# A change to a kernel

A Trainium2 kernel in raw Bass. Each change is traced through the code before it is run; then its result is given, and at the end why.

## The inputs

From the reference program:

~~~python
kernel_name = 'mk_adj_preln_d1_adj_512_a08dc8'
_drawn_inputs = setup_inputs
def setup_inputs(seed: int = 0):
    np.random.seed(seed)
    _w = jnp.asarray
    def _rec_inputs():
        import jax
        import jax.numpy as jnp
        _gk = jax.random.key(seed)
        x = -0.0002928 + 1 * jax.random.normal(jax.random.fold_in(_gk, 1), (8, 2048, 512), jnp.float32)
        _a = jax.random.bernoulli(jax.random.fold_in(_gk, 2), 0.00195312, (8, 2048, 2048))
        _a = jnp.logical_or(_a, jnp.swapaxes(_a, -1, -2))
        _a = jnp.logical_or(_a, jnp.eye(2048, dtype=bool))
        adj = _a.astype(jnp.int32)
        return x, adj
    x, adj = _rec_inputs()
    def _L0_gnn_setup():
        import jax, jax.numpy as jnp
        import numpy as np
        NEG_SLOPE = 0.2
        key = jax.random.key(seed)
        k1, k2, k3, k4, k5 = jax.random.split(key, 5)
        B, N, H = (8, 1024, 512)
        node_features = jax.random.normal(k1, (B, N, H), dtype=jnp.float32)
        adjacency_matrix = jax.random.randint(k2, (B, N, N), 0, 2, dtype=jnp.int32)
        scale = 1.0 / np.sqrt(2 * H)
        attn_w_src = jax.random.uniform(k3, (H,), jnp.float32, -scale, scale)
        attn_w_dst = jax.random.uniform(k4, (H,), jnp.float32, -scale, scale)
        attn_b = jax.random.uniform(k5, (1,), jnp.float32, -scale, scale)
        return {'node_features': node_features, 'adjacency_matrix': adjacency_matrix, 'attn_w_src': attn_w_src, 'attn_w_dst': attn_w_dst, 'attn_b': attn_b}
    _L0_gnn_all = _L0_gnn_setup()
    _L0_gnn_in = {k: v for k, v in _L0_gnn_all.items() if k in ('attn_w_src', 'attn_w_dst', 'attn_b', )}
    del _L0_gnn_all
    return {
        "x": x,
        "adj": adj,
        "L0_gnn_attn_w_src": _L0_gnn_in["attn_w_src"],
        "L0_gnn_attn_w_dst": _L0_gnn_in["attn_w_dst"],
        "L0_gnn_attn_b": _L0_gnn_in["attn_b"],
    }
def setup_inputs(seed=0):
    import zlib
    import numpy as np
    out = dict(_drawn_inputs(seed))
    spreads = {}
    factors = {}
    for name, (base, spread) in spreads.items():
        noise = np.random.default_rng([zlib.crc32(name.encode()), seed]).standard_normal(out[name].shape)
        drawn = base * np.exp(spread * noise) if base else spread * noise
        out[name] = jnp.asarray(drawn.astype(out[name].dtype))
    for name, factor in factors.items():
        out[name] = (out[name] * factor).astype(out[name].dtype)
    return out
~~~

## The kernel

This version passes the check below. Parts that the changes do not touch are left out, as marked.

~~~python
from contextlib import ExitStack
import concourse.bass as bass
from concourse import mybir
F32 = mybir.dt.float32
F16 = mybir.dt.float16
BF16 = mybir.dt.bfloat16
I32 = mybir.dt.int32
ALU = mybir.AluOpType
ACT = mybir.ActivationFunctionType
AX = mybir.AxisListType
P = 128
SLOPE = 0.2
STEEP = 1.0 - SLOPE
EPS = 1e-5
P_SCALE = 4096.0
H_SCALE = 512.0
TINY = 2.0 ** -60
ROW_SCALE = 2.0 ** -65
LOWEST = -3.0e38
class Batch:
    def __init__(self, index, units, tiles, quarters, rows, slot, first=False, last=False):
        self.index, self.units, self.tiles, self.quarters, self.rows = index, units, tiles, quarters, rows
        self.slot = slot
        self.first = first
        self.last = last
def gnn_layer(nc, x, adj, w_src, w_dst, attn_b, out):
    B, N, H = x.shape
    T = N // P
    WIDE = 4
    Q = T // WIDE
    I = WIDE * P
    STEPS = Q * T
    MAIN = 460
    REST = H - MAIN
    HC = H + 2
    AHEAD = 2
# ... lines 37 to 39 left out
    row_scratch = nc.dram_tensor("row_scratch", [B, 2 * T * P], F32, kind="Internal").ap()
    HALVES = 2
    PER_QUARTER = 6
    NORM_STEP = [T * (t // PER_QUARTER) + 1 + 2 * (t % PER_QUARTER) for t in range(T)]
    SUM_STEP = [s + 3 if s % T < T - 5 else s + 5 for s in NORM_STEP]
    ROWS_STEP = SUM_STEP[-1] + 2
    D_MIN_STEP = (Q - 1) * T
    MASK_STEP = [[q * T + 3 * k for k in range(WIDE)] for q in range(Q)]
    TOP_STEP = [[[s + 1 + h for h in range(HALVES)] for s in MASK_STEP[q]] for q in range(Q)]
    MASK_STEP[Q - 1][0] = D_MIN_STEP - 2
    GATE_STEP = [TOP_STEP[q][WIDE - 1][HALVES - 1] for q in range(Q)]
    nc.disable_value_cache = True
    with ExitStack() as ctx:
        def sb(name, shape, dt):
            return ctx.enter_context(nc.sbuf_tensor(name, shape, dt))
        def ps(name, shape, dt):
            return ctx.enter_context(nc.psum_tensor(name, shape, dt))
        def sem(name):
            return ctx.enter_context(nc.semaphore(name))
# ... lines 59 to 61 left out
        h_hi = sb("h_hi", [P, 2, T, HC], F16)
        h_lo = sb("h_lo", [P, 2, T, HC], F16)
# ... lines 64 to 66 left out
        h_full = sb("h_full", [P, 2, H], F32)
        prod = sb("prod", [P, 2, H], F32)
        prod_junk = sb("prod_junk", [P, 2, H], BF16)
        max_junk = sb("max_junk", [P, N], BF16)
# ... lines 71 to 74 left out
        d_row = sb("d_row", [P, N], F32)
        s_row = sb("s_row", [P, 2, I], F32)
        w_src_b = sb("w_src_b", [P, H], F32)
        w_dst_b = sb("w_dst_b", [P, H], F32)
        bias_b = sb("bias_b", [P, 1], F32)
        bias_steep = sb("bias_steep", [P, 1], F32)
        ident_f = sb("ident_f", [P, P], F32)
        ident_b = sb("ident_b", [P, P], BF16)
        ident_i = sb("ident_i", [P, P], I32)
        stats = sb("stats", [P, 2, 6], F32)
        mean_var = sb("mean_var", [P, 2, 2], F32)
        var_eps = sb("var_eps", [P, 1], F32)
        minus_half = sb("minus_half", [P, 1], F32)
        rstd = sb("rstd", [P, 2], F32)
        shift = sb("shift", [P, 2], F32)
        mean_rstd = sb("mean_rstd", [P, 1], F32)
        dots = sb("dots", [P, 2 * T], F32)
# ... lines 92 to 111 left out
        acc = ps("acc", [P, WIDE, 512], F32)
# ... lines 113 to 115 left out
        weights_loaded = sem("weights_loaded")
        adj_loaded = [sem(f"adj_loaded{i}") for i in range(2)]
        x_norm_loaded = [sem(f"x_norm_loaded{i}") for i in range(4)]
        x_res_loaded = [sem(f"x_res_loaded{i}") for i in range(WIDE)]
        stored = [sem(f"stored{i}") for i in range(WIDE)]
        rows_written = sem("rows_written")
        d_row_loaded = sem("d_row_loaded")
        s_row_loaded = [sem(f"s_row_loaded{i}") for i in range(2)]
        const_step = sem("const_step")
        consts_ready = sem("consts_ready")
        bias_scaled = sem("bias_scaled")
        stats_raw = sem("stats_raw")
        stats_ready = sem("stats_ready")
# ... lines 129 to 131 left out
        shift_ready = sem("shift_ready")
        h_full_ready = sem("h_full_ready")
        h_hi_ready = sem("h_hi_ready")
        h_lo_ready = sem("h_lo_ready")
        prod_ready = sem("prod_ready")
        dot_ready = sem("dot_ready")
        rows_turned = sem("rows_turned")
        rows_ready = sem("rows_ready")
        d_min_ready = sem("d_min_ready")
        lift_raw_ready = sem("lift_raw_ready")
        lift_ready = sem("lift_ready")
        s_steep_ready = sem("s_steep_ready")
        d_steep_ready = sem("d_steep_ready")
# ... lines 145 to 147 left out
        part_ready = sem("part_ready")
# ... lines 149 to 168 left out
        x_added = [sem(f"x_added{w}") for w in range(WIDE)]
        def known_below(n, limit):
            return isinstance(n, int) and n < limit
        def batch_at(n):
            return Batch(n, STEPS * n, T * n, Q * n, N * n, n % 2, n == 0, n == B - 1)
        def over_batches(eng, body):
            with eng.Fori(0, B // 2 - 1) as pair:
                held = [eng.snap(pair * (2 * c)) for c in (1, STEPS, T, Q, N)]
                b0, b1, b2 = (Batch(*(h + c * k for h, c in zip(held, (1, STEPS, T, Q, N))), k % 2)
                              for k in range(3))
                body(b0, b1)
                body(b1, b2)
            body(batch_at(B - 2), batch_at(B - 1))
            body(batch_at(B - 1), None)
        first = batch_at(0)
        block = ctx.enter_context(nc.Block())
        def norm_products(eng, nb, t):
            n = nb.tiles + t
            eng.wait_ge(h_full_ready, n + 1)
            for v, w in enumerate((w_dst_b, w_src_b)):
                if not known_below(n, 1):
                    eng.wait_ge(dot_ready, 2 * n - 1 + v)
                eng.tensor_tensor(prod[:, v, :], h_full[:, t % 2, :], w[:, :], ALU.mult).then_inc(prod_ready, 1)
        def norm_low(eng, nb, t):
            eng.wait_ge(h_hi_ready, nb.tiles + t + 1)
            eng.tensor_tensor(h_lo[:, nb.slot, t, 0:H], h_full[:, t % 2, :], h_hi[:, nb.slot, t, 0:H],
                              ALU.subtract).then_inc(h_lo_ready, 1)
        @block.sync
        def _(sp):
            def load_x_norm(b, i):
                if not (b.first and i < 4):
                    sp.wait_ge(h_full_ready, b.tiles + i - 3)
                sp.dma_start(x_norm[:, i % 4, :], x_rows[bass.ds(b.rows + P * i, P), :]) \
                    .then_inc(x_norm_loaded[i % 4], 16)
            def load_adj(b, i):
                if not (b.first and i < 2):
                    sp.wait_ge(mask_ready, b.tiles + i - 1)
                sp.dma_start(adj_int[:, i % 2, :], adj_rows[bass.ds(b.rows + P * i, P), :]) \
                    .then_inc(adj_loaded[i % 2], 16)
            def wait_result(g, w):
                if w % 2 == 0:
                    sp.wait_ge(acc_read[w], g + 2)
                else:
                    sp.wait_ge(x_added[w], g + 1)
                sp.wait_ge(rest_added, g + 2)
            def load_x_res(b, q):
                for w in range(WIDE):
                    if not (b.first and q == 0):
                        wait_result(b.quarters + q - 1, w)
                    sp.dma_start(x_res[:, w, :], x_rows[bass.ds(b.rows + I * q + P * w, P), :]) \
                        .then_inc(x_res_loaded[w], 16)
            def store(b, q):
                for w in range(WIDE):
                    wait_result(b.quarters + q, w)
                    sp.dma_start(out_rows[bass.ds(b.rows + I * q + P * w, P), :], out_sb[:, w, :]) \
                        .then_inc(stored[w], 16)
            def write_rows(nb):
                sp.wait_ge(rows_ready, nb.index + 1)
                sp.dma_start(row_scratch[bass.ds(nb.index, 1), :].rearrange("a (r p) -> (a r) p", p=P), rows_sb[:, :]) \
                    .then_inc(rows_written, 16)
            def load_d_row(nb):
                sp.wait_ge(d_top_ready, nb.quarters)
                sp.wait_ge(rows_written, 16 * (nb.index + 1))
                sp.dma_start(d_row[:, :], row_scratch[bass.ds(nb.index, 1), 0:N].partition_broadcast(P)) \
                    .then_inc(d_row_loaded, 16)
            def load_s_row(b, q):
                if not (b.first and q == 0):
                    sp.wait_ge(score_ready, b.units + T * (q - 1) + 1)
                sp.wait_ge(rows_written, 16 * (b.index + 1))
                sp.dma_start(s_row[:, q % 2, :],
                             row_scratch[bass.ds(b.index, 1), N + I * q:N + I * (q + 1)].partition_broadcast(P)) \
                    .then_inc(s_row_loaded[q % 2], 16)
            sp.dma_start(w_src_b[:, :], w_src.rearrange("(a h) -> a h", a=1).partition_broadcast(P)) \
                .then_inc(weights_loaded, 16)
            sp.dma_start(w_dst_b[:, :], w_dst.rearrange("(a h) -> a h", a=1).partition_broadcast(P)) \
                .then_inc(weights_loaded, 16)
            sp.dma_start(bias_b[:, :], attn_b.rearrange("(a h) -> a h", a=1).partition_broadcast(P)) \
                .then_inc(weights_loaded, 16)
            for t in range(T):
                load_x_norm(first, t)
                if t == 4:
                    load_adj(first, 0)
                    load_adj(first, 1)
            load_adj(first, 2)
            load_adj(first, 3)
            write_rows(first)
            load_d_row(first)
            load_s_row(first, 0)
            for i in range(T, T + 4):
                load_x_norm(first, i)
            for i in range(WIDE, WIDE + 2):
                load_adj(first, i)
            load_x_res(first, 0)
            def steps(b, after):
                for s in range(STEPS):
                    q = s // T
                    for p in range(Q):
                        for k in range(WIDE):
                            i = WIDE * (p + 1) + k + 2
                            if s == MASK_STEP[p][k] and (i < T or after):
                                load_adj(b, i)
                    if s % T == 1 and q > 0:
                        store(b, q - 1)
                        load_x_res(b, q)
                    for t in range(T):
                        if s == NORM_STEP[t] + 2 and after and (t + 4 < T or not after.last):
                            load_x_norm(after, t + 4)
                    if s == ROWS_STEP and after:
                        write_rows(after)
                        load_d_row(after)
                    if s == q * T + 10 and q < Q - 1:
                        load_s_row(b, q + 1)
                    if s == (Q - 1) * T + 10 and after:
                        load_s_row(after, 0)
                store(b, Q - 1)
                if after:
                    load_x_res(after, 0)
# ... lines 286 to 289 left out
        def _(pool):
            nc.gpsimd.memset(ident_f[:, :], 0.0).then_inc(const_step, 1)
            nc.gpsimd.memset(minus_half[:, :], -0.5).then_inc(consts_ready, 1)
            nc.gpsimd.memset(row_mul[:, :], STEEP).then_inc(const_step, 1)
            pool.wait_ge(const_step, 2)
            nc.gpsimd.memset(row_mul[0:T, :], ROW_SCALE).then_inc(consts_ready, 1)
            nc.gpsimd.affine_select(out=ident_f[:, :], in_=ident_f[:, :], compare_op=ALU.not_equal, fill=1.0,
                                    base=0, pattern=[[-1, P]], channel_multiplier=1).then_inc(const_step, 1)
            pool.wait_ge(const_step, 3)
            nc.gpsimd.tensor_copy(ident_b[:, :], ident_f[:, :]).then_inc(consts_ready, 1)
            nc.gpsimd.tensor_copy(ident_i[:, :], ident_f[:, :]).then_inc(consts_ready, 1)
            nc.gpsimd.memset(h_hi[:, :, :, H:HC], H_SCALE).then_inc(consts_ready, 1)
            pool.wait_ge(weights_loaded, 48)
            pool.nop(nofuse=True)
            nc.gpsimd.tensor_scalar(bias_steep[:, :], bias_b[:, :], STEEP, None, ALU.mult).then_inc(bias_scaled, 1)
            pool.wait_ge(bias_scaled, 1)
            nc.gpsimd.tensor_copy(row_add[:, :], bias_steep[0:2 * T, :]).then_inc(bias_scaled, 1)
            pool.wait_ge(bias_scaled, 2)
            nc.gpsimd.memset(row_add[0:T, :], 0.0).then_inc(consts_ready, 1)
            pool.wait_ge(consts_ready, 6)
            def norm_scalars(nb, t):
                n = nb.tiles + t
                pool.wait_ge(stats_ready, n + 1)
                pool.nop(nofuse=True)
                nc.gpsimd.tensor_scalar(var_eps[:, :], mean_var[:, t % 2, 1:2], EPS, H_SCALE ** -2,
                                        ALU.add, ALU.mult).then_inc(var_ready, 1)
                if not known_below(n, 2):
                    pool.wait_ge(h_full_ready, n - 1)
                pool.wait_ge(var_ready, n + 1)
                nc.gpsimd.tensor_tensor(rstd[:, t % 2:t % 2 + 1], var_eps[:, :], minus_half[:, :],
                                        ALU.pow).then_inc(rstd_ready, 1)
                pool.wait_ge(rstd_ready, n + 1)
                nc.gpsimd.tensor_tensor(mean_rstd[:, :], mean_var[:, t % 2, 0:1], rstd[:, t % 2:t % 2 + 1],
                                        ALU.mult).then_inc(mean_rstd_ready, 1)
                pool.wait_ge(mean_rstd_ready, n + 1)
                pool.nop(nofuse=True)
                nc.gpsimd.tensor_scalar(shift[:, t % 2:t % 2 + 1], mean_rstd[:, :], -1.0, None,
                                        ALU.mult).then_inc(shift_ready, 1)
            def batch_scalars(nb):
                pool.wait_ge(d_min_ready, nb.index + 1)
                pool.nop(nofuse=True)
                nc.gpsimd.tensor_scalar(lift_raw[:, :], d_min[:, :], -SLOPE / ROW_SCALE, 1.0,
                                        ALU.mult, ALU.add).then_inc(lift_raw_ready, 1)
                if not nb.first:
                    pool.wait_ge(gate_ready, nb.quarters)
                    pool.wait_ge(exp_bias_ready, nb.index)
                pool.wait_ge(lift_raw_ready, nb.index + 1)
                pool.nop(nofuse=True)
                nc.gpsimd.tensor_scalar(lift[:, :], lift_raw[:, :], 1.0, None, ALU.max).then_inc(lift_ready, 1)
                pool.wait_ge(dot_ready, 2 * nb.tiles + 2 * T)
                pool.nop(nofuse=True)
                nc.gpsimd.tensor_scalar(s_steep[:, :], dots[:, T:2 * T], STEEP, bias_steep[:, 0:1],
                                        ALU.mult, ALU.add).then_inc(s_steep_ready, 1)
            def fix_adj(nb, q, k):
                t = WIDE * q + k
                pool.wait_ge(adj_loaded[k % 2], 8 * nb.tiles + 16 * (t // 2 + 1))
                nc.gpsimd.tensor_tensor(adj_int[:, k % 2, t * P:(t + 1) * P], adj_int[:, k % 2, t * P:(t + 1) * P],
                                        ident_i[:, :], ALU.add).then_inc(adj_fixed, 1)
            def gates(nb, q):
                g = nb.quarters + q
                pool.wait_ge(d_top_ready, g + 1)
                pool.nop(nofuse=True)
                nc.gpsimd.tensor_scalar(d_max[:, :], d_top[:, :], TINY, 1.0 / ROW_SCALE,
                                        ALU.add, ALU.mult).then_inc(d_max_ready, 1)
                pool.wait_ge(d_max_ready, g + 1)
                pool.wait_ge(s_steep_ready, nb.index + 1)
                pool.nop(nofuse=True)
                nc.gpsimd.tensor_scalar(w_low[:, :], d_max[:, :], SLOPE, None, ALU.mult).then_inc(w_parts_ready, 1)
                nc.gpsimd.tensor_scalar(w_high[:, :], d_max[:, :], STEEP, None, ALU.mult).then_inc(w_parts_ready, 1)
                pool.wait_ge(w_parts_ready, 2 * (g + 1))
                nc.gpsimd.tensor_tensor(w_sum[:, :], w_high[:, :], s_steep[:, WIDE * q:WIDE * (q + 1)],
                                        ALU.add).then_inc(w_sum_ready, 1)
                pool.wait_ge(w_sum_ready, g + 1)
                pool.nop(nofuse=True)
                nc.gpsimd.tensor_scalar(w_pos[:, :], w_sum[:, :], 0.0, None, ALU.max).then_inc(w_pos_ready, 1)
                pool.wait_ge(w_pos_ready, g + 1)
                nc.gpsimd.tensor_tensor(w_max[:, :], w_low[:, :], w_pos[:, :], ALU.add).then_inc(w_max_ready, 1)
                pool.wait_ge(w_max_ready, g + 1)
                pool.wait_ge(lift_ready, nb.index + 1)
                pool.nop(nofuse=True)
                if not known_below(g, 1):
                    pool.wait_ge(gate_diag_ready, g)
                    pool.nop(nofuse=True)
                nc.gpsimd.tensor_scalar(gate[:, :], w_max[:, :], lift[:, 0:1], -1.0 / TINY,
                                        ALU.add, ALU.mult).then_inc(gate_ready, 1)
            def add_x(b, q, w):
                g = b.quarters + q
                pool.wait_ge(acc_read[w], g + 2)
                pool.wait_ge(x_res_loaded[w], 16 * g + 16)
                nc.gpsimd.tensor_tensor(out_sb[:, w, 0:MAIN], out_sb[:, w, 0:MAIN], x_res[:, w, 0:MAIN],
                                        ALU.add).then_inc(x_added[w], 1)
            for t in range(T):
                norm_scalars(first, t)
            for k in range(WIDE):
                fix_adj(first, 0, k)
            batch_scalars(first)
            gates(first, 0)
            def steps(b, after):
                for s in range(STEPS):
                    q = s // T
                    for p in range(Q):
                        nq, nb = (p + 1, b) if p < Q - 1 else (0, after)
                        if nb:
                            for k in range(WIDE):
                                if s == max(MASK_STEP[p][k] - 2, 0):
                                    fix_adj(nb, nq, k)
                            if s == GATE_STEP[p]:
                                gates(nb, nq)
                    if s % T == 0 and q > 0:
                        add_x(b, q - 1, 1)
                        add_x(b, q - 1, 3)
                    if after:
                        done = NORM_STEP.index(s - 2) if s - 2 in NORM_STEP else None
                        if done is not None:
                            norm_products(pool, after, done)
                        if s in NORM_STEP:
                            norm_scalars(after, NORM_STEP.index(s))
                        if done is not None:
                            norm_low(pool, after, done)
                        if s == D_MIN_STEP:
                            batch_scalars(after)
                add_x(b, Q - 1, 1)
                add_x(b, Q - 1, 3)
            over_batches(pool, steps)
        @block.scalar
        def _(act):
            def normalise(nb, t):
                n = nb.tiles + t
                act.wait_ge(x_norm_loaded[t % 4], 4 * nb.tiles + 16 * (t // 4 + 1))
                act.wait_ge(shift_ready, n + 1)
                if not known_below(n, 2):
                    act.wait_ge(h_lo_ready, n - 1)
                nc.scalar.activation(h_full[:, t % 2, :], x_norm[:, t % 4, :], ACT.Relu,
                                     bias=shift[:, t % 2:t % 2 + 1],
                                     scale=rstd[:, t % 2:t % 2 + 1]).then_inc(h_full_ready, 1)
                act.wait_ge(h_full_ready, n + 1)
                if not nb.first:
                    act.wait_ge(unit_done, nb.units - STEPS + 1)
                nc.scalar.activation(h_hi[:, nb.slot, t, 0:H], h_full[:, t % 2, :],
                                     ACT.Copy).then_inc(h_hi_ready, 1)
            def sum_products(nb, t):
                n = nb.tiles + t
                for v in range(2):
                    act.wait_ge(prod_ready, 2 * n + v + 1)
                    if t == 0 and v == 0 and not nb.first:
                        act.wait_ge(rows_turned, nb.index)
                        act.wait_ge(s_steep_ready, nb.index)
                        act.wait_ge(d_steep_ready, nb.index)
                        act.wait_ge(exp_bias_ready, nb.index)
                    nc.scalar.activation(prod_junk[:, v, :], prod[:, v, :], ACT.Copy, scale=1.0 / H_SCALE,
                                         accum_out=dots[:, v * T + t:v * T + t + 1]).then_inc(dot_ready, 1)
            def set_exp_bias(nb):
                if not nb.first:
                    act.wait_ge(prob_ready, nb.units)
                act.wait_ge(lift_ready, nb.index + 1)
                act.wait_ge(dot_ready, 2 * nb.tiles + 2 * T)
                nc.scalar.activation(exp_bias[:, :], dots[:, 0:T], ACT.Identity,
                                     bias=lift[:, 0:1]).then_inc(exp_bias_ready, 1)
            def probabilities(b, s):
                u = b.units + s
                j = s % T
                act.wait_ge(score_ready, u + 1)
                if s == 0:
                    act.wait_ge(exp_bias_ready, b.index + 1)
                nc.scalar.activation(prob[:, s % 2, :], score[:, s % 2, :], ACT.Exp,
                                     bias=exp_bias[:, j:j + 1]).then_inc(prob_ready, 1)
                act.wait_ge(prob_ready, u + 1)
                nc.scalar.activation(prob_hi[:, s % 4, :], prob[:, s % 2, :], ACT.Copy,
                                     scale=P_SCALE).then_inc(prob_hi_ready, 1)
            def scale_result(b, q, w):
                g = b.quarters + q
                act.wait_ge(inv_ready, g + 1)
                act.wait_ge(stored[w], 16 * g + 16)
                if w < WIDE - 1:
                    act.wait_ge(acc_ready, (WIDE - 1) * g + w + 1)
                else:
                    act.wait_ge(unit_done, b.units + T * (q + 1))
                nc.scalar.activation(out_sb[:, w, 0:MAIN], acc[:, w, 0:MAIN], ACT.Copy,
                                     scale=inv_sum[:, w:w + 1]).then_inc(acc_read[w], 1)
            for t in range(T + 1):
                if t < T:
                    normalise(first, t)
                if t > 0:
                    sum_products(first, t - 1)
            set_exp_bias(first)
            for s in range(AHEAD):
                probabilities(first, s)
            def steps(b, after):
                for s in range(STEPS):
                    a = s + AHEAD
                    if a == STEPS and after:
                        set_exp_bias(after)
                    if s % T == T - 1:
                        scale_result(b, s // T, 1)
                    if a < STEPS or after:
                        probabilities(b if a < STEPS else after, a % STEPS)
                    if after:
                        for t in range(T):
                            if s == NORM_STEP[t] + 2:
                                normalise(after, t)
                            if s == SUM_STEP[t]:
                                sum_products(after, t)
                    if s % T == T - 1:
                        scale_result(b, s // T, 3)
            over_batches(act, steps)
        @block.vector
        def _(dve):
            def norm_stats(nb, t):
                n = nb.tiles + t
                dve.wait_ge(x_norm_loaded[t % 4], 4 * nb.tiles + 16 * (t // 4 + 1))
                nc.vector.bn_stats(stats[:, t % 2, :], x_norm[:, t % 4, :]).then_inc(stats_raw, 1)
            def norm_mean_var(nb, t):
                n = nb.tiles + t
                dve.wait_ge(stats_raw, n + 1)
                if not known_below(n, 2):
                    dve.wait_ge(shift_ready, n - 1)
                dve.nop(nofuse=True)
                nc.vector.bn_aggr(mean_var[:, t % 2, :], stats[:, t % 2, :]).then_inc(stats_ready, 1)
            def take_rows(nb):
                dve.wait_ge(consts_ready, 6)
                dve.wait_ge(rows_turned, nb.index + 1)
                if not nb.first:
                    dve.wait_ge(rows_written, 16 * nb.index)
                nc.vector.tensor_scalar(rows_sb[:, :], rows_ps[0:2 * T, 0:P], row_mul[:, 0:1], row_add[:, 0:1],
                                        ALU.mult, ALU.add).then_inc(rows_ready, 1)
            def take_d_min(nb):
                dve.wait_ge(d_row_loaded, 16 * (nb.index + 1))
                if not nb.first:
                    dve.wait_ge(lift_raw_ready, nb.index)
                nc.vector.tensor_reduce(d_min[:, :], d_row[:, :], AX.X, ALU.min).then_inc(d_min_ready, 1)
            def make_mask(nb, q, k):
                g = nb.quarters + q
                dve.wait_ge(adj_fixed, nb.tiles + WIDE * q + k + 1)
                if not known_below(g, 2):
                    dve.wait_ge(mask_turned, T * (g - 1) + 1)
                nc.vector.tensor_scalar(mask[:, q % 2, k, :], adj_int[:, k % 2, :], 0.0, TINY,
                                        ALU.is_equal, ALU.max).then_inc(mask_ready, 1)
            def search_mask(nb, q, k, h):
                n = nb.tiles + WIDE * q + k
                g = nb.quarters + q
                cols = slice(h * N // HALVES, (h + 1) * N // HALVES)
                if h == 0:
                    dve.wait_ge(mask_ready, n + 1)
                    dve.wait_ge(d_row_loaded, 16 * (nb.index + 1))
                if not known_below(n, 1):
                    dve.wait_ge(part_ready, HALVES * n)
                if k == 0 and not known_below(g, 1):
                    dve.wait_ge(d_top_ready, g)
                dve.nop(nofuse=True)
                nc.vector.tensor_tensor_reduce(max_junk[:, cols], d_row[:, cols], mask[:, q % 2, k, cols], 1.0,
                                               LOWEST, ALU.subtract, ALU.max,
                                               d_part[:, h, k:k + 1]).then_inc(part_ready, 1)
            def join_parts(nb, q):
                g = nb.quarters + q
                dve.wait_ge(part_ready, HALVES * WIDE * (g + 1))
                if not known_below(g, 1):
                    dve.wait_ge(d_max_ready, g)
                nc.vector.tensor_tensor(d_top[:, :], d_part[:, 0, :], d_part[:, 1, :],
                                        ALU.max).then_inc(d_top_ready, 1)
            def set_d_steep(nb):
                if not nb.first:
                    dve.wait_ge(score_ready, nb.units)
                dve.wait_ge(dot_ready, 2 * nb.tiles + 2 * T)
                nc.vector.tensor_scalar(d_steep[:, :], dots[:, 0:T], -STEEP, None,
                                        ALU.mult).then_inc(d_steep_ready, 1)
            def scores(b, s):
                u = b.units + s
                q, j = s // T, s % T
                if s == 0:
                    dve.wait_ge(d_steep_ready, b.index + 1)
                if j == 0:
                    dve.wait_ge(s_row_loaded[q % 2], 8 * b.quarters + 16 * (q // 2 + 1))
                dve.wait_ge(mask_turned, u + 1)
                nc.vector.scalar_tensor_tensor(score[:, s % 2, :], s_row[:, q % 2, :], d_steep[:, j:j + 1],
                                               gate_ps[s % 2][:, 0:I], ALU.max, ALU.add).then_inc(score_ready, 1)
            def low_halves(b, s):
                u = b.units + s
                dve.wait_ge(prob_hi_ready, u + 1)
                nc.vector.scalar_tensor_tensor(prob_lo[:, s % 4, :], prob[:, s % 2, :], P_SCALE,
                                               prob_hi[:, s % 4, :], ALU.mult,
                                               ALU.subtract).then_inc(prob_lo_ready, 1)
            def take_rest(b, q):
                g = b.quarters + q
                dve.wait_ge(rest_ready, g + 1)
                dve.wait_ge(rest_added, g + 1)
                for w in range(1, WIDE, 2):
                    dve.wait_ge(acc_read[w], g + 1)
                columns = acc_rest[:, 0:WIDE * (REST + 1)].rearrange("p (w c) -> p w c", w=WIDE)
                nc.vector.reciprocal(inv_sum[:, :], columns[:, :, REST]).then_inc(inv_ready, 1)
                nc.vector.tensor_copy(rest_sb[:, :, :], columns[:, :, 0:REST]).then_inc(rest_read, 1)
            def finish(b, q, w):
                g = b.quarters + q
                dve.wait_ge(acc_ready, (WIDE - 1) * g + w + 1)
                dve.wait_ge(inv_ready, g + 1)
                dve.wait_ge(x_res_loaded[w], 16 * g + 16)
                dve.wait_ge(stored[w], 16 * g + 16)
                nc.vector.scalar_tensor_tensor(out_sb[:, w, 0:MAIN], acc[:, w, 0:MAIN], inv_sum[:, w:w + 1],
                                               x_res[:, w, 0:MAIN], ALU.mult, ALU.add).then_inc(acc_read[w], 1)
            def finish_rest(b, q):
                g = b.quarters + q
# ... lines 590 to 598 left out
            def diagonals(nb, q):
                g = nb.quarters + q
                dve.wait_ge(gate_ready, g + 1)
                if not known_below(g, 2):
                    dve.wait_ge(mask_turned, T * (g - 1) + 1)
                for k in range(WIDE):
                    last = nc.vector.tensor_scalar(gate_diag[:, q % 2, k, :], ident_b[:, :], gate[:, k:k + 1],
                                                   None, ALU.mult)
                last.then_inc(gate_diag_ready, 1)
            dve.sem_inc(rest_read, 1)
            dve.sem_inc(rest_added, 1)
            for w in range(WIDE):
                dve.sem_inc(acc_read[w], 1)
                dve.sem_inc(stored[w], 16)
            dve.wait_ge(weights_loaded, 48)
            for t in range(T + 2):
                if t < T:
                    norm_stats(first, t)
                    norm_mean_var(first, t)
                if t > 1:
                    norm_products(dve, first, t - 2)
                    norm_low(dve, first, t - 2)
            take_rows(first)
            set_d_steep(first)
            for k in range(WIDE):
                make_mask(first, 0, k)
            take_d_min(first)
            for k in range(WIDE):
                for h in range(HALVES):
                    search_mask(first, 0, k, h)
            join_parts(first, 0)
            diagonals(first, 0)
            scores(first, 0)
            scores(first, 1)
            low_halves(first, 0)
            def steps(b, after):
                for s in range(STEPS):
                    q = s // T
                    a = s + AHEAD
                    if a == STEPS and after:
                        set_d_steep(after)
                    if a < STEPS or after:
                        scores(b if a < STEPS else after, a % STEPS)
                    if s % T == T - 1:
                        take_rest(b, q)
                    if a - 1 < STEPS or after:
                        low_halves(b if a - 1 < STEPS else after, (a - 1) % STEPS)
                    if s % T == T - 1:
                        finish(b, q, 0)
                        finish(b, q, 2)
                    if s % T == 0 and q > 0:
                        finish_rest(b, q - 1)
                    if after:
                        for t in range(T):
                            if s == NORM_STEP[t]:
                                norm_stats(after, t)
                        if s == ROWS_STEP:
                            take_rows(after)
                        if s == D_MIN_STEP:
                            take_d_min(after)
                    for p in range(Q):
                        nq, nb = (p + 1, b) if p < Q - 1 else (0, after)
                        if nb:
                            for k in range(WIDE):
                                if s == MASK_STEP[p][k]:
                                    make_mask(nb, nq, k)
                                for h in range(HALVES):
                                    if s == TOP_STEP[p][k][h]:
                                        search_mask(nb, nq, k, h)
                            if s == GATE_STEP[p]:
                                join_parts(nb, nq)
                            if s == GATE_STEP[p] + 2:
                                diagonals(nb, nq)
                    if after:
                        for t in range(T):
                            if s == NORM_STEP[t]:
                                norm_mean_var(after, t)
                finish_rest(b, Q - 1)
            over_batches(dve, steps)
        @block.tensor
        def _(pe):
            def turn_rows(nb):
                pe.wait_ge(dot_ready, 2 * nb.tiles + 2 * T)
                if not nb.first:
                    pe.wait_ge(rows_ready, nb.index)
                nc.tensor.transpose(rows_ps[0:2 * T, 0:P], dots[:, :], ident_f[:, :]).then_inc(rows_turned, 1)
            def turn_masks(b, s):
                u = b.units + s
                q, j = s // T, s % T
                if j == 0:
                    pe.wait_ge(gate_diag_ready, b.quarters + q + 1)
                    pe.wait_ge(mask_ready, b.tiles + WIDE * (q + 1))
                for k in range(WIDE):
                    last = nc.tensor.matmul(gate_ps[s % 2][:, k * P:(k + 1) * P],
                                            mask[:, q % 2, k, j * P:(j + 1) * P], gate_diag[:, q % 2, k, :],
                                            start=True, stop=True)
                last.then_inc(mask_turned, 1)
            def multiply(b, s):
                u = b.units + s
                q, j = s // T, s % T
                if s == 0:
                    pe.wait_ge(h_lo_ready, b.tiles + T)
                hi = h_hi[:, b.slot, j, :]
                lo = h_lo[:, b.slot, j, :]
                start, stop = j == 0, j == T - 1
                if start:
                    pe.wait_ge(rest_read, b.quarters + q + 1)
                for w in range(WIDE):
                    p_hi = prob_hi[:, s % 4, w * P:(w + 1) * P]
# ... lines 708 to 718 left out
                for w in range(WIDE):
                    if start:
                        pe.wait_ge(acc_read[w], b.quarters + q + 1)
                    p_hi = prob_hi[:, s % 4, w * P:(w + 1) * P]
                    p_lo = prob_lo[:, s % 4, w * P:(w + 1) * P]
                    main = acc[:, w, 0:MAIN]
                    nc.tensor.matmul(main, p_hi, hi[:, 0:MAIN], start=start, stop=False)
                    nc.tensor.matmul(main, p_hi, lo[:, 0:MAIN], start=False, stop=False)
                    last = nc.tensor.matmul(main, p_lo, hi[:, 0:MAIN], start=False, stop=stop)
                    if stop and w < WIDE - 1:
                        last.then_inc(acc_ready, 1)
                last.then_inc(unit_done, 1)
            pe.wait_ge(consts_ready, 6)
            turn_rows(first)
            turn_masks(first, 0)
            turn_masks(first, 1)
            def steps(b, after):
                for s in range(STEPS):
                    a = s + AHEAD
                    if s == ROWS_STEP and after:
                        turn_rows(after)
                    pe.wait_ge(prob_lo_ready, b.units + s + 1)
                    if a < STEPS or after:
                        turn_masks(b if a < STEPS else after, a % STEPS)
                    multiply(b, s)
            over_batches(pe, steps)
_INS = ["x", "adj", "L0_gnn_attn_w_src", "L0_gnn_attn_w_dst", "L0_gnn_attn_b"]
def kernel(**inputs):
# ... lines 747 to 752 left out
    for name in _INS:
        a = _np.ascontiguousarray(inputs[name])
        arrays[f"in_{name}_dram"] = a
        args.append(nc.dram_tensor(f"in_{name}_dram", a.shape, _mybir.dt.from_np(a.dtype), kind="ExternalInput").ap())
    x = arrays["in_x_dram"]
    args.append(nc.dram_tensor("out_0_dram", x.shape, _mybir.dt.from_np(x.dtype), kind="ExternalOutput").ap())
# ... lines 759 to 762 left out
~~~

## The check

Each version is built for the chip and then run in the instruction-level simulator with its race detector on. The run must end, and the outputs must be finite and agree with the reference within bounds. A version can fail by a data race, a semaphore race, a deadlock, NaN or inf, wrong values, a read of memory that it has not written, or a refusal by the build. The simulator fills memory that was never written with NaN and refuses most reads of bytes that still belong to an earlier tile. The race detector takes semaphore waits and drains, with what follows from them, as order. Queue order serves between TensorE's matmuls and transposes, except in the row-tile case below; on another engine it does not order a compute instruction's write after an earlier compute instruction's read, whatever the distance. It also counts as data races, when nothing orders them, two engines on one PSUM bank and 32-partition quadrant, reads included; two matmuls from different row tiles of one tiling mode into one bank and quadrant; and two Pool instructions in which different Q7 cores both read or both write the same 16 partitions, the cores being counted from each operand's start partition. A wait on an engine's compute instruction covers its earlier compute instructions. Most reads of SBUF or PSUM bytes last written under another tensor's name are refused, padding included.

## Change 1, to the kernel above

~~~diff
--- before.py
+++ after.py
@@ -48,6 +48,8 @@
     TOP_STEP = [[[s + 1 + h for h in range(HALVES)] for s in MASK_STEP[q]] for q in range(Q)]
     MASK_STEP[Q - 1][0] = D_MIN_STEP - 2
     GATE_STEP = [TOP_STEP[q][WIDE - 1][HALVES - 1] for q in range(Q)]
+    FIRST_MASK = [8, 10, 13, 15]
+    FIRST_LOAD = [4, 6, 12, 14]
     nc.disable_value_cache = True
     with ExitStack() as ctx:
         def sb(name, shape, dt):
@@ -80,6 +82,8 @@
         bias_steep = sb("bias_steep", [P, 1], F32)
         ident_f = sb("ident_f", [P, P], F32)
         ident_b = sb("ident_b", [P, P], BF16)
+        ones_f = sb("ones_f", [P, P], F32)
+        d_diag = sb("d_diag", [P, 2, P], F32)
         ident_i = sb("ident_i", [P, P], I32)
         stats = sb("stats", [P, 2, 6], F32)
         mean_var = sb("mean_var", [P, 2, 2], F32)
@@ -119,7 +123,7 @@
         x_res_loaded = [sem(f"x_res_loaded{i}") for i in range(WIDE)]
         stored = [sem(f"stored{i}") for i in range(WIDE)]
         rows_written = sem("rows_written")
-        d_row_loaded = sem("d_row_loaded")
+        d_row_ready = sem("d_row_ready")
         s_row_loaded = [sem(f"s_row_loaded{i}") for i in range(2)]
         const_step = sem("const_step")
         consts_ready = sem("consts_ready")
@@ -135,6 +139,8 @@
         h_lo_ready = sem("h_lo_ready")
         prod_ready = sem("prod_ready")
         dot_ready = sem("dot_ready")
+        d_diag_ready = sem("d_diag_ready")
+        d_spread = sem("d_spread")
         rows_turned = sem("rows_turned")
         rows_ready = sem("rows_ready")
         d_min_ready = sem("d_min_ready")
@@ -182,17 +188,6 @@
             body(batch_at(B - 1), None)
         first = batch_at(0)
         block = ctx.enter_context(nc.Block())
-        def norm_products(eng, nb, t):
-            n = nb.tiles + t
-            eng.wait_ge(h_full_ready, n + 1)
-            for v, w in enumerate((w_dst_b, w_src_b)):
-                if not known_below(n, 1):
-                    eng.wait_ge(dot_ready, 2 * n - 1 + v)
-                eng.tensor_tensor(prod[:, v, :], h_full[:, t % 2, :], w[:, :], ALU.mult).then_inc(prod_ready, 1)
-        def norm_low(eng, nb, t):
-            eng.wait_ge(h_hi_ready, nb.tiles + t + 1)
-            eng.tensor_tensor(h_lo[:, nb.slot, t, 0:H], h_full[:, t % 2, :], h_hi[:, nb.slot, t, 0:H],
-                              ALU.subtract).then_inc(h_lo_ready, 1)
         @block.sync
         def _(sp):
             def load_x_norm(b, i):
@@ -230,7 +225,7 @@
                 sp.wait_ge(d_top_ready, nb.quarters)
                 sp.wait_ge(rows_written, 16 * (nb.index + 1))
                 sp.dma_start(d_row[:, :], row_scratch[bass.ds(nb.index, 1), 0:N].partition_broadcast(P)) \
-                    .then_inc(d_row_loaded, 16)
+                    .then_inc(d_row_ready, 16)
             def load_s_row(b, q):
                 if not (b.first and q == 0):
                     sp.wait_ge(score_ready, b.units + T * (q - 1) + 1)
@@ -246,13 +241,10 @@
                 .then_inc(weights_loaded, 16)
             for t in range(T):
                 load_x_norm(first, t)
-                if t == 4:
-                    load_adj(first, 0)
-                    load_adj(first, 1)
-            load_adj(first, 2)
-            load_adj(first, 3)
+                for k in range(WIDE):
+                    if t == FIRST_LOAD[k]:
+                        load_adj(first, k)
             write_rows(first)
-            load_d_row(first)
             load_s_row(first, 0)
             for i in range(T, T + 4):
                 load_x_norm(first, i)
@@ -299,6 +291,7 @@
             nc.gpsimd.tensor_copy(ident_b[:, :], ident_f[:, :]).then_inc(consts_ready, 1)
             nc.gpsimd.tensor_copy(ident_i[:, :], ident_f[:, :]).then_inc(consts_ready, 1)
             nc.gpsimd.memset(h_hi[:, :, :, H:HC], H_SCALE).then_inc(consts_ready, 1)
+            nc.gpsimd.memset(ones_f[:, :], 1.0).then_inc(consts_ready, 1)
             pool.wait_ge(weights_loaded, 48)
             pool.nop(nofuse=True)
             nc.gpsimd.tensor_scalar(bias_steep[:, :], bias_b[:, :], STEEP, None, ALU.mult).then_inc(bias_scaled, 1)
@@ -306,7 +299,7 @@
             nc.gpsimd.tensor_copy(row_add[:, :], bias_steep[0:2 * T, :]).then_inc(bias_scaled, 1)
             pool.wait_ge(bias_scaled, 2)
             nc.gpsimd.memset(row_add[0:T, :], 0.0).then_inc(consts_ready, 1)
-            pool.wait_ge(consts_ready, 6)
+            pool.wait_ge(consts_ready, 7)
             def norm_scalars(nb, t):
                 n = nb.tiles + t
                 pool.wait_ge(stats_ready, n + 1)
@@ -325,6 +318,17 @@
                 pool.nop(nofuse=True)
                 nc.gpsimd.tensor_scalar(shift[:, t % 2:t % 2 + 1], mean_rstd[:, :], -1.0, None,
                                         ALU.mult).then_inc(shift_ready, 1)
+            def norm_products(nb, t):
+                n = nb.tiles + t
+                pool.wait_ge(h_full_ready, n + 1)
+                for v, w in enumerate((w_dst_b, w_src_b)):
+                    pool.wait_ge(dot_ready, 2 * n - 1 + v)
+                    nc.gpsimd.tensor_tensor(prod[:, v, :], h_full[:, t % 2, :], w[:, :],
+                                            ALU.mult).then_inc(prod_ready, 1)
+            def norm_low(nb, t):
+                pool.wait_ge(h_hi_ready, nb.tiles + t + 1)
+                nc.gpsimd.tensor_tensor(h_lo[:, nb.slot, t, 0:H], h_full[:, t % 2, :], h_hi[:, nb.slot, t, 0:H],
+                                        ALU.subtract).then_inc(h_lo_ready, 1)
             def batch_scalars(nb):
                 pool.wait_ge(d_min_ready, nb.index + 1)
                 pool.nop(nofuse=True)
@@ -378,10 +382,14 @@
                 pool.wait_ge(x_res_loaded[w], 16 * g + 16)
                 nc.gpsimd.tensor_tensor(out_sb[:, w, 0:MAIN], out_sb[:, w, 0:MAIN], x_res[:, w, 0:MAIN],
                                         ALU.add).then_inc(x_added[w], 1)
-            for t in range(T):
-                norm_scalars(first, t)
-            for k in range(WIDE):
-                fix_adj(first, 0, k)
+            for t in range(T + 1):
+                if t < T:
+                    norm_scalars(first, t)
+                if t > 0:
+                    norm_low(first, t - 1)
+                for k in range(WIDE):
+                    if t == FIRST_MASK[k] - 1:
+                        fix_adj(first, 0, k)
             batch_scalars(first)
             gates(first, 0)
             def steps(b, after):
@@ -401,11 +409,11 @@
                     if after:
                         done = NORM_STEP.index(s - 2) if s - 2 in NORM_STEP else None
                         if done is not None:
-                            norm_products(pool, after, done)
+                            norm_products(after, done)
                         if s in NORM_STEP:
                             norm_scalars(after, NORM_STEP.index(s))
                         if done is not None:
-                            norm_low(pool, after, done)
+                            norm_low(after, done)
                         if s == D_MIN_STEP:
                             batch_scalars(after)
                 add_x(b, Q - 1, 1)
@@ -419,6 +427,8 @@
                 act.wait_ge(shift_ready, n + 1)
                 if not known_below(n, 2):
                     act.wait_ge(h_lo_ready, n - 1)
+                    if nb.first:
+                        act.wait_ge(dot_ready, 2 * (n - 1))
                 nc.scalar.activation(h_full[:, t % 2, :], x_norm[:, t % 4, :], ACT.Relu,
                                      bias=shift[:, t % 2:t % 2 + 1],
                                      scale=rstd[:, t % 2:t % 2 + 1]).then_inc(h_full_ready, 1)
@@ -430,7 +440,7 @@
             def sum_products(nb, t):
                 n = nb.tiles + t
                 for v in range(2):
-                    act.wait_ge(prod_ready, 2 * n + v + 1)
+                    act.wait_ge(prod_ready, 2 * (n - T) + v + 1)
                     if t == 0 and v == 0 and not nb.first:
                         act.wait_ge(rows_turned, nb.index)
                         act.wait_ge(s_steep_ready, nb.index)
@@ -466,11 +476,24 @@
                     act.wait_ge(unit_done, b.units + T * (q + 1))
                 nc.scalar.activation(out_sb[:, w, 0:MAIN], acc[:, w, 0:MAIN], ACT.Copy,
                                      scale=inv_sum[:, w:w + 1]).then_inc(acc_read[w], 1)
-            for t in range(T + 1):
+            def spread_diagonal(t):
+                act.wait_ge(dot_ready, 2 * t + 1)
+                if t > 1:
+                    act.wait_ge(d_spread, t - 1)
+                nc.scalar.activation(d_diag[:, t % 2, :], ident_f[:, :], ACT.Copy,
+                                     scale=dots[:, t:t + 1]).then_inc(d_diag_ready, 1)
+            def take_d_row(w):
+                act.wait_ge(d_spread, WIDE * (w + 1))
+                nc.scalar.activation(d_row[:, I * w:I * (w + 1)], acc[:, w, 0:I], ACT.Copy,
+                                     scale=ROW_SCALE).then_inc(d_row_ready, 16 // WIDE)
+            act.wait_ge(consts_ready, 7)
+            for t in range(T + 3):
                 if t < T:
                     normalise(first, t)
-                if t > 0:
-                    sum_products(first, t - 1)
+                if t > 2:
+                    spread_diagonal(t - 3)
+                    if (t - 3) % WIDE == WIDE - 1:
+                        take_d_row((t - 3) // WIDE)
             set_exp_bias(first)
             for s in range(AHEAD):
                 probabilities(first, s)
@@ -505,15 +528,24 @@
                     dve.wait_ge(shift_ready, n - 1)
                 dve.nop(nofuse=True)
                 nc.vector.bn_aggr(mean_var[:, t % 2, :], stats[:, t % 2, :]).then_inc(stats_ready, 1)
+            def first_dots(t):
+                dve.wait_ge(h_full_ready, t + 1)
+                for v, w in enumerate((w_dst_b, w_src_b)):
+                    if t > 0:
+                        dve.wait_ge(dot_ready, 2 * t - 1 + v)
+                    dve.nop(nofuse=True)
+                    nc.vector.tensor_tensor_reduce(max_junk[:, v * H:(v + 1) * H], h_full[:, t % 2, :], w[:, :],
+                                                   1.0 / H_SCALE, 0.0, ALU.mult, ALU.add,
+                                                   dots[:, v * T + t:v * T + t + 1]).then_inc(dot_ready, 1)
             def take_rows(nb):
-                dve.wait_ge(consts_ready, 6)
+                dve.wait_ge(consts_ready, 7)
                 dve.wait_ge(rows_turned, nb.index + 1)
                 if not nb.first:
                     dve.wait_ge(rows_written, 16 * nb.index)
                 nc.vector.tensor_scalar(rows_sb[:, :], rows_ps[0:2 * T, 0:P], row_mul[:, 0:1], row_add[:, 0:1],
                                         ALU.mult, ALU.add).then_inc(rows_ready, 1)
             def take_d_min(nb):
-                dve.wait_ge(d_row_loaded, 16 * (nb.index + 1))
+                dve.wait_ge(d_row_ready, 16 * (nb.index + 1))
                 if not nb.first:
                     dve.wait_ge(lift_raw_ready, nb.index)
                 nc.vector.tensor_reduce(d_min[:, :], d_row[:, :], AX.X, ALU.min).then_inc(d_min_ready, 1)
@@ -530,8 +562,15 @@
                 cols = slice(h * N // HALVES, (h + 1) * N // HALVES)
                 if h == 0:
                     dve.wait_ge(mask_ready, n + 1)
-                    dve.wait_ge(d_row_loaded, 16 * (nb.index + 1))
-                if not known_below(n, 1):
+                if known_below(n, WIDE):
+                    dve.wait_ge(d_row_ready, 16 * (h + 1) // HALVES)
+                elif h == 0:
+                    dve.wait_ge(d_row_ready, 16 * (nb.index + 1))
+                if known_below(n, WIDE):
+                    dve.wait_ge(dot_ready, 2 * T)
+                    if k + h:
+                        dve.wait_ge(part_ready, WIDE * h + k)
+                else:
                     dve.wait_ge(part_ready, HALVES * n)
                 if k == 0 and not known_below(g, 1):
                     dve.wait_ge(d_top_ready, g)
@@ -610,22 +649,24 @@
             for w in range(WIDE):
                 dve.sem_inc(acc_read[w], 1)
                 dve.sem_inc(stored[w], 16)
-            dve.wait_ge(weights_loaded, 48)
             for t in range(T + 2):
                 if t < T:
                     norm_stats(first, t)
                     norm_mean_var(first, t)
+                if t == 0:
+                    dve.wait_ge(weights_loaded, 48)
                 if t > 1:
-                    norm_products(dve, first, t - 2)
-                    norm_low(dve, first, t - 2)
+                    first_dots(t - 2)
+                for k in range(WIDE):
+                    if t == FIRST_MASK[k]:
+                        make_mask(first, 0, k)
             take_rows(first)
             set_d_steep(first)
             for k in range(WIDE):
-                make_mask(first, 0, k)
+                search_mask(first, 0, k, 0)
             take_d_min(first)
             for k in range(WIDE):
-                for h in range(HALVES):
-                    search_mask(first, 0, k, h)
+                search_mask(first, 0, k, 1)
             join_parts(first, 0)
             diagonals(first, 0)
             scores(first, 0)
@@ -728,7 +769,11 @@
                     if stop and w < WIDE - 1:
                         last.then_inc(acc_ready, 1)
                 last.then_inc(unit_done, 1)
-            pe.wait_ge(consts_ready, 6)
+            pe.wait_ge(consts_ready, 7)
+            for t in range(T):
+                pe.wait_ge(d_diag_ready, t + 1)
+                nc.tensor.matmul(acc[:, t // WIDE, P * (t % WIDE):P * (t % WIDE + 1)], ones_f[:, :],
+                                 d_diag[:, t % 2, :], start=True, stop=True).then_inc(d_spread, 1)
             turn_rows(first)
             turn_masks(first, 0)
             turn_masks(first, 1)
~~~

### Trace

1. Hunks in order.
- FIRST_MASK = [8, 10, 13, 15] and FIRST_LOAD = [4, 6, 12, 14] are added.
- SBUF gains `ones_f` (512 B per partition) and `d_diag` (1024 B).
- `d_row_loaded` becomes `d_row_ready`; `d_diag_ready` and `d_spread` are new.
- The shared `norm_products`/`norm_low` become Pool-only.
- SP interleaves the first adjacency loads with x loads and drops `load_d_row(first)`.
- Pool adds the `ones_f` memset, waits 7 constants, and runs `norm_low` and `fix_adj` inside its prologue.
- ACT adds a `dot_ready` wait in `normalise`, shifts the tile index in the `prod_ready` count by T, and replaces first-batch sums by `spread_diagonal` and `take_d_row`.
- DVE adds `first_dots` (writes `max_junk`, `dots`), alters `search_mask` waits, and moves masks and searches.
- PE adds 16 matmuls into `acc` banks 0 to 3.

2. Constants. `consts_ready` is raised by minus_half, row_mul, ident_b, ident_i, h_hi tail, ones_f and row_add: 7. Every visible wait now says 7. `ident_f` is finished before `const_step` 3, which Pool waits for, so the 7 covers it for ACT and PE. DVE no longer meets masks after `take_rows`; do they need constants? `make_mask` uses immediates, and `diagonals`, which reads `ident_b`, still follows the wait in `take_rows`. Closed.

3. Weights. `dve.wait_ge(weights_loaded, 48)` moves to the end of t = 0; `first_dots(0)` runs at t = 2. Closed.

4. Is `h_full` overwritten under a reader in the first batch? `normalise(2)` writes slot 0. Readers of tile 0 are ACT's own copy, Pool's `norm_low(0)` and DVE's `first_dots(0)`. The waits are `h_lo_ready` 1 (itself after `h_hi_ready` 1) and `dot_ready` 2. At t = 8 they are 7 and 14, which cover tile 6 fully. At t = 15 they are 14 and 28, covering tile 13. For batch 1, n = 16, the `dot_ready` wait is absent, but ACT has passed `set_exp_bias(first)`, which waits `dot_ready` 32. Closed by that line.

5. `max_junk` and `dots` in `first_dots`. For t = 1, v = 0 waits 1 and v = 1 waits 2: each is the previous write of the same 512-column slice. At t = 15 the waits are 29 and 30. Each `dots` column is written once. The result is sum(h_full·w)/512 with a zero seed, the same value that the former scaled Copy accumulated. Operand order matches `search_mask` (scale, seed, two ops, result), and the accumulated output is fp32. Both tensor inputs start at partition 0. The bf16 elementwise junk is the same width as `prod_junk`; no reader uses it.

6. `dot_ready` now has two incrementing engines. DVE takes it to 32; ACT adds from 33 in batch 1. Could an ACT increment stand in for a DVE one? ACT itself waits for 32 before any `sum_products`, so no. Pool's first `norm_products` has n = 16 and waits 31 and 32, met already; `prod` has no earlier reader. n = 17 waits 33 and 34, the two sums of tile 16. ACT waits `prod_ready` 2·0+1 = 1 for n = 16 and 2 for v = 1, matching Pool's count from zero. Closed.

7. Diagonals. `spread_diagonal(0)` waits `dot_ready` 1, column 0 written. `spread_diagonal(2)` waits `d_spread` 1, so the matmul reading slot 0 is over. `spread_diagonal(15)` waits `dot_ready` 31 and `d_spread` 14. PE waits `d_diag_ready` t+1 each time. The later ACT overwrite of `dots` waits `exp_bias_ready` 1, an ACT instruction after every spread. Closed.

8. PSUM. Matmul t writes bank t//4, columns 128·(t%4). Four `start=True` matmuls share each bank, but none accumulates; the Trainium skill's PSUM page says `first_mm` clears bits, not data, so earlier columns survive. `take_d_row(w)` waits `d_spread` 4(w+1), all writes to bank w, while PE can only be in banks above w. Full extent is 512 fp32, one bank. The later `multiply` write to `acc`: `acc_read[w]` is pre-seeded, so does it order after the ACT read? PE waits `prob_lo_ready` 1, which follows `prob_hi_ready` from ACT, issued after `take_d_row(3)`. Closed there.

9. Value of the broadcast. ones.T @ diag(d) gives d[p] in column p on every row; column 512w+128c+p is tile 4w+c, the order of the DRAM row. ROW_SCALE equals `row_mul` on rows 0 to T-1. Operands are both fp32 with fp32 PSUM output. Small matmul rounding only moves a row shift and a gate bound, not a feature value.

10. `d_row_ready`. ACT adds 4 four times; the DMA adds 16 per later batch. h = 0 waits 8, covering columns 0:1024; h = 1 waits 16. `take_d_min` waits 16 before reading all. Can the batch-1 DMA land among ACT's increments? `load_d_row` waits `d_top_ready` 4, behind DVE searches that waited 16. No. That same wait orders the overwrite after reads. Does a mixed semaphore break a rule? The skill's overview says compute semaphores increment by 1, and its DMA page asks for a dedicated semaphore at 0 at first DMA use. Here ACT adds 4 and the first DMA finds 16. `stored` likewise starts at 16 by `sem_inc` before its DMAs, which bears on the zero rule but not on an engine instruction adding 4. This stays a residual risk.

11. Search order. `part_ready` waits are none, 1, 2, 3 for h = 0 and 4 to 7 for h = 1, matching issue order; `dot_ready` 32 covers the junk writes. `mask_ready` 1 to 4 were awaited at h = 0. Next n = 4 waits 8. `join_parts` waits 8. Closed.

12. Deadlock in the prologue. SP issues adj 0 at t = 4 and adj 1 at t = 6. Pool fixes them at t = 7 and 9; DVE masks at 8 and 10. SP t = 12 waits `h_full_ready` 9, then adj 2 waits `mask_ready` 1: satisfied by DVE t = 8. Pool fixes 2 at t = 12, DVE masks at 13. SP t = 14 waits `h_full_ready` 11 and `mask_ready` 2, then issues adj 3; Pool fixes at 14, DVE masks at 15. x tile 13 is queued between them, before DVE t = 13 needs it. Normalise(t) needs `first_dots(t-2)`, run at DVE t, which needs h tile t-2. Pool's `norm_low(t-1)` needs normalise(t-1), which needs `norm_low(t-3)` and dots through t-3: earlier work. No cycle.

13. Prologue tail. ACT finishes the spreads, PE then turns rows, DVE takes rows, SP writes them and `load_s_row(first, 0)` still waits `rows_written` 16. `d_min_ready` 1 releases `batch_scalars`, `d_top_ready` 1 releases `gates`; neither wait precedes its producer on one queue.

14. Left-out parts: part of `multiply`, `finish_rest` and some allocations are not printed, so nothing is claimed about them. The growth of 1536 B is small.

15. Forecast: no fault stands. The riskiest new access is the reuse of `acc` by PE after ACT reads it; `pe.wait_ge(prob_lo_ready, b.units + s + 1)` closes it. The remaining doubt is the increment of 4 on the shared `d_row_ready`. A pass is expected.

Verdict before the run: it passes the check (chance of passing: 80 in 100).

### Result

The version passed the check.

## Why change 1 passed

A near version deadlocked:

~~~text
DeadlockException: Deadlock detected!
simulate(): machine quiescent with 41 timeline(s) still parked — deadlock:
  core 0 I-11657: parked on SemWait { wait: SyncWait { sync_type: semaphore, id: 157, ant_name: Some("prob_hi_ready"), wait_mode: sem_ge_reg, wait_value: None, wait_reg: Some("DVE_tmp_11654") }, receive_overhead_ns: 7 }
  core 0 I-18139: parked on SemWait { wait: SyncWait { sync_type: semaphore, id: 158, ant_name: Some("prob_lo_ready"), wait_mode: sem_ge_reg, wait_value: None, wait_reg: Some("PE_tmp_18136") }, receive_overhead_ns: 29 }
~~~

From that version to this one:

~~~diff
--- before.py
+++ after.py
@@ -441,5 +441,5 @@
                 n = nb.tiles + t
                 for v in range(2):
-                    act.wait_ge(prod_ready, 2 * n + v + 1)
+                    act.wait_ge(prod_ready, 2 * (n - T) + v + 1)
                     if t == 0 and v == 0 and not nb.first:
                         act.wait_ge(rows_turned, nb.index)
~~~

The easiest place to break is the count of `prod_ready`. Before the change, the prologue's sixteen `norm_products(dve, first, t - 2)` calls raised it 32 times. Now `first_dots` writes `dots` directly and raises only `dot_ready`, so the first `prod_ready` increments come from Pool's `norm_products(after, done)` for tile n = 16. The line `act.wait_ge(prod_ready, 2 * (n - T) + v + 1)` asks for 1 and 2 there, which Pool supplies: its own waits, `dot_ready` 31 and 32, are already met.

The near version kept `2 * n + v + 1`, so ACT asked for 33 at n = 16. Pool can raise `prod_ready` only to 2, because n = 17 first waits for `h_full_ready` 18, from the `normalise` that ACT has not issued. ACT and Pool wait on each other. ACT's later `probabilities` never run, so DVE's `low_halves` stays on `prob_hi_ready` and PE on `prob_lo_ready`. Those are the two parked waits in the message. They are consequences; the message lines shown do not name the `prod_ready` wait, so the root is read from the one differing line, which alone separates the deadlock from the pass. The deciding rule comes from the code: an absolute `wait_ge` value must be the count that the semaphore reaches with the increment waited for, and that increment must not itself depend on anything that the waiter issues after the wait. `dot_ready` keeps its old numbering because `first_dots` still raises it 32 times.

The trace in hindsight. The forecast was right. Step 6 decided it: it counted `prod_ready` from zero for n = 16 and matched ACT's waits of 1 and 2 to Pool's two increments, with `dot_ready` already at 32. Step 6 did not go on to say what an unshifted count would do; the near run shows it. Step 10 left the increment of 4 on `d_row_ready` as a doubt; the pass settles it for the checker, while a chip run is not run. Step 14 set aside the left-out lines and rested nothing on them.

To carry over. When a change moves an engine's prologue work off a semaphore that later waits count in absolute values, recount every remaining wait on it from the first surviving increment, here `prod_ready` shifted by 2 * T.
